# A change to a kernel

A Trainium2 kernel in raw Bass. Each change is traced through the code before it is run; then its result is given, and at the end why.

## The inputs

The reference program's inputs, by name, type and shape:

~~~text
r_bottom_output: float32 [512, 128]
ids: int32 [512, 26]
tbl_0: float32 [1000, 128]
tbl_1: float32 [125000, 128]
tbl_2: float32 [1250, 128]
tbl_3: float32 [1250, 128]
tbl_4: float32 [1250, 128]
tbl_5: float32 [1250, 128]
tbl_6: float32 [1000, 128]
tbl_7: float32 [1250, 128]
tbl_8: float32 [1250, 128]
tbl_9: float32 [1250, 128]
tbl_10: float32 [12500, 128]
tbl_11: float32 [1000, 128]
tbl_12: float32 [12500, 128]
tbl_13: float32 [1250, 128]
tbl_14: float32 [1000, 128]
tbl_15: float32 [1250, 128]
tbl_16: float32 [1000, 128]
tbl_17: float32 [12500, 128]
tbl_18: float32 [1000, 128]
tbl_19: float32 [1250, 128]
tbl_20: float32 [1000, 128]
tbl_21: float32 [12500, 128]
tbl_22: float32 [12500, 128]
tbl_23: float32 [1250, 128]
tbl_24: float32 [1000, 128]
tbl_25: float32 [12500, 128]
W_top1: float32 [479, 512]
b_top1: float32 [512]
W_top2: float32 [512, 256]
b_top2: float32 [256]
W_top3: float32 [256, 1]
~~~

## The kernel

This version passes the check below.

~~~python
from contextlib import ExitStack
import concourse.bass as bass
from concourse import mybir
F32 = mybir.dt.float32
F32R = mybir.dt.float32r
I32 = mybir.dt.int32
ALU = mybir.AluOpType
ACT = mybir.ActivationFunctionType
ROWS = [1000, 125000, 1250, 1250, 1250, 1250, 1000, 1250, 1250, 1250, 12500, 1000, 12500,
        1250, 1000, 1250, 1000, 12500, 1000, 1250, 1000, 12500, 12500, 1250, 1000, 12500]
TABLES = len(ROWS)
P = 128
Q = 32
NQ = P // Q
BATCH = 512
BLOCKS = BATCH // P
D = 128
FEATS = TABLES + 1
ONEHOT = [f for f in range(TABLES) if ROWS[f] == min(ROWS)][:8]
GATHERED = [f for f in range(TABLES) if f not in ONEHOT]
VCH = 8
VROWS = min(ROWS) // VCH
ORDER = [0] + [1 + f for f in ONEHOT] + [1 + f for f in GATHERED]
DENSE = 1 + len(ONEHOT)
ACT_CODES = 1
TPT = 4
WIDE = len(GATHERED) % TPT
TILES = len(GATHERED) // TPT
SPAN = P // TPT // NQ
SPANS = Q // SPAN
GATHERS = WIDE + SPANS * TILES
PART = {"a": range(0, TILES // 2), "b": range(TILES // 2, TILES)}
KPAIR = (FEATS - 1) // 2
PAIRS = FEATS * KPAIR
KS = [(1, 6), (6, 10), (10, 14)]
ZCH = 3
ZROWS = PAIRS // ZCH
H1, H2 = 512, 256
N1, N2 = H1 // P, H2 // P
BANK = 512
GPB = SPAN // 2
def pair_rows():
    rows = []
    for k in range(1, KPAIR + 1):
        for f in range(FEATS):
            a, b = sorted((ORDER[f], ORDER[(f + k) % FEATS]))
            rows.append(a * FEATS - a * (a + 1) // 2 + b - a - 1)
    return rows
def build(nc, ids_gather, row_base, ids_onehot, bottom, table_rows, onehot_tables, w1_pairs, w1_bottom, b1,
          w2, b2, w3, out):
    with ExitStack() as ctx:
        def sb(name, shape, dt=F32):
            return ctx.enter_context(nc.sbuf_tensor(name, shape, dt))
        def psum(name, shape):
            return ctx.enter_context(nc.psum_tensor(name, shape, F32))
        def sem(name):
            return ctx.enter_context(nc.semaphore(name))
        NK = len(ONEHOT)
        ids_g = sb("ids_g", [P, BLOCKS * GATHERS], I32)
        base_sb = sb("base_sb", [P, BLOCKS * GATHERS], I32)
        rows_g = sb("rows_g", [P, BLOCKS * GATHERS], I32)
        ids_o = sb("ids_o", [NK, BATCH], I32)
        bottom_sb = sb("bottom_sb", [P, BLOCKS, D])
        w1p_sb = sb("w1p_sb", [ZROWS, ZCH, H1])
        w1b_sb = sb("w1b_sb", [P, H1])
        w2_sb = sb("w2_sb", [P, N1, H2])
        w3_sb = sb("w3_sb", [P, N2])
        b1_sb = sb("b1_sb", [P, N1])
        b2_sb = sb("b2_sb", [P, N2])
        ident = sb("ident", [P, P])
        first_ids = sb("first_ids", [VROWS, BATCH], I32)
        ids_r = sb("ids_r", [NK, BATCH], F32R)
        pick = sb("pick", [NK, NK, VROWS], F32R)
        ids_all = sb("ids_all", [VROWS, NK, BATCH])
        table = sb("table", [VROWS, NK, VCH, D])
        row_i = sb("row_i", [VROWS, VCH], I32)
        row_of = sb("row_of", [VROWS, VCH])
        minus_row = sb("minus_row", [VROWS, VCH])
        distance = sb("distance", [VROWS, BATCH])
        high = [sb(f"high{i}", [VROWS, VCH, D], F32R) for i in range(2)]
        low = [sb(f"low{i}", [VROWS, VCH, D], F32R) for i in range(2)]
        onehot = [sb(f"onehot{i}", [VROWS, VCH, BATCH], F32R) for i in range(2)]
        denseT = sb("denseT", [P, DENSE, BATCH])
        emb = sb("emb", [P, GATHERS, D])
        featT = sb("featT", [P, Q, NQ, Q])
        gram = sb("gram", [P, Q, FEATS])
        gramT = sb("gramT", [P, FEATS + KPAIR, Q])
        pairs = sb("pairs", [P, PAIRS])
        pairsT = sb("pairsT", [ZROWS, ZCH, P])
        h1T = sb("h1T", [P, N1, P])
        h2T = sb("h2T", [P, N2, P])
        y_sb = sb("y_sb", [1, BATCH])
        psT = {"a": psum("psTa", [P, 4, P]), "b": psum("psTb", [P, 4, P])}
        psG = [psum(f"psG{i}", [P, 2, BANK]) for i in range(2)]
        psZ = psum("psZ", [P, 4, P])
        psM = psum("psM", [P, 4, P])
        ids_in = sem("ids_in")
        first_ids_in = sem("first_ids_in")
        onehot_ids_in = sem("onehot_ids_in")
        ids_r_ready = sem("ids_r_ready")
        pick_ready = sem("pick_ready")
        spread_done = sem("spread_done")
        spread_out = sem("spread_out")
        bottom_in = sem("bottom_in")
        weights_in = sem("weights_in")
        table_in = [sem(f"table_in{k}") for k in range(NK)]
        rows_ready = sem("rows_ready")
        ident_zero = sem("ident_zero")
        ident_ready = sem("ident_ready")
        iota_done = sem("iota_done")
        row_of_ready = sem("row_of_ready")
        pad_ready = sem("pad_ready")
        high_ready = sem("high_ready")
        low_ready = sem("low_ready")
        onehot_dve = sem("onehot_dve")
        onehot_act = sem("onehot_act")
        distance_ready = sem("distance_ready")
        lookup_done = sem("lookup_done")
        lookup_out = sem("lookup_out")
        bottomT_done = sem("bottomT_done")
        bottomT_ready = sem("bottomT_ready")
        gathered = [sem(f"gathered{k}") for k in range(GATHERS)]
        transposed = {g: sem(f"transposed_{g}") for g in PART}
        feat_in = {g: sem(f"feat_in_{g}") for g in PART}
        wide_transposed = sem("wide_transposed")
        wide_in = sem("wide_in")
        dense_in = sem("dense_in")
        gram_done = sem("gram_done")
        gram_act = sem("gram_act")
        gram_dve = sem("gram_dve")
        gramT_ready = sem("gramT_ready")
        pairs_act = sem("pairs_act")
        pairs_dve = sem("pairs_dve")
        pairsT_done = sem("pairsT_done")
        pairsT_act = sem("pairsT_act")
        pairsT_dve = sem("pairsT_dve")
        h1_done = sem("h1_done")
        h1_act = sem("h1_act")
        h1_dve = sem("h1_dve")
        h2_done = sem("h2_done")
        h2_ready = sem("h2_ready")
        y_done = sem("y_done")
        y_ready = sem("y_ready")
        out_written = sem("out_written")
        WEIGHT_DMAS = 6
        def spread_psum(k):
            return (psZ, psM)[k % 2][0:VROWS].rearrange("p a b -> p (a b)")
        def gram_block(span, j):
            return psG[span % 2][Q * j:Q * (j + 1), :, 0:GPB * NQ * FEATS].rearrange(
                "p b (i s) -> p b i s", i=GPB)[:, :, :, j * FEATS:(j + 1) * FEATS]
        def gram_to(span, j):
            return gram[Q * j:Q * (j + 1), span * SPAN:(span + 1) * SPAN, :].rearrange(
                "p (b i) g -> p b i g", b=2)
        def feat_to(span, part):
            lo = DENSE + WIDE + TPT * PART[part].start
            hi = DENSE + WIDE + TPT * PART[part].stop
            return featT[:, span * SPAN:(span + 1) * SPAN, :, lo:hi].rearrange("p i j f -> p (i j) f")
        def feat_from(part):
            return psT[part][:, 0:len(PART[part]), :].rearrange("p q (f s) -> p s (q f)", f=TPT)
        def dense_from(t, span):
            return denseT[:, :, bass.ts(t, P)].rearrange("p f (j i) -> p i j f", j=NQ)[
                :, span * SPAN:(span + 1) * SPAN]
        def band(k0, k1):
            return bass.AP(gramT, k0 * Q, [[(FEATS + KPAIR) * Q, P], [Q, k1 - k0], [Q + 1, FEATS]])
        def pairs_to(k0, k1):
            return pairs[:, (k0 - 1) * FEATS:(k1 - 1) * FEATS].rearrange("p (k f) -> p k f", f=FEATS)
        block = ctx.enter_context(nc.Block())
        @block.sync
        def _(sp):
            sp.dma_start(ids_g[:], ids_gather).then_inc(ids_in, 16)
            sp.dma_start(base_sb[:], row_base).then_inc(ids_in, 16)
            sp.dma_start(first_ids[:], ids_onehot[0:1, :].to_broadcast([VROWS, BATCH])).then_inc(first_ids_in, 16)
            sp.dma_start(ids_o[:], ids_onehot).then_inc(onehot_ids_in, 16)
            for k in range(NK):
                if k >= 2:
                    sp.wait_ge(high_ready, k - 1)
                sp.dma_start(table[:, k], onehot_tables[k].rearrange("(p c) d -> p c d", c=VCH))\
                    .then_inc(table_in[k], 16)
                if k == 1:
                    sp.dma_start(bottom_sb[:], bottom.rearrange("(t p) d -> p t d", p=P)).then_inc(bottom_in, 16)
            sp.wait_ge(high_ready, NK)
            sp.dma_start(w1b_sb[:], w1_bottom).then_inc(weights_in, 16)
            sp.dma_start(w1p_sb[:], w1_pairs.rearrange("(c p) n -> p c n", c=ZCH)).then_inc(weights_in, 16)
            sp.dma_start(w2_sb[:], w2.rearrange("(c p) n -> p c n", c=N1)).then_inc(weights_in, 16)
            sp.dma_start(b1_sb[:], b1).then_inc(weights_in, 16)
            sp.dma_start(b2_sb[:], b2).then_inc(weights_in, 16)
            sp.dma_start(w3_sb[:], w3).then_inc(weights_in, 16)
            sp.wait_ge(y_ready, BLOCKS)
            sp.dma_start(out, y_sb[:]).then_inc(out_written, 16)
            sp.wait_ge(out_written, 16)
        @block.gpsimd
        def _(pool):
            nc.gpsimd.iota(row_i[:], pattern=[[1, VCH]], base=0, channel_multiplier=VCH).then_inc(iota_done, 1)
            nc.gpsimd.memset(ident[:], 0.0).then_inc(ident_zero, 1)
            pool.wait_ge(ident_zero, 1)
            nc.gpsimd.affine_select(out=ident[:], in_=ident[:], compare_op=ALU.not_equal, fill=1.0, base=0,
                                    pattern=[[-1, P]], channel_multiplier=1).then_inc(ident_ready, 1)
            pool.wait_ge(rows_ready, 1)
            def gather(t, k):
                if t > 0:
                    pool.wait_ge(gathered[k], 16 * t)
                col = t * GATHERS + k
                nc.gpsimd.indirect_dma_start(
                    out=emb[:, k, :], out_offset=None, in_=table_rows[:],
                    in_offset=bass.IndirectOffsetOnAxis(ap=rows_g[:, col:col + 1], axis=0),
                ).then_inc(gathered[k], 16)
            for t in range(BLOCKS):
                if t > 0:
                    pool.wait_ge(wide_transposed, t)
                for k in range(WIDE):
                    gather(t, k)
                for s in range(SPANS):
                    for part in PART:
                        if t > 0:
                            pool.wait_ge(transposed[part], SPANS * (t - 1) + s + 1)
                        for q in PART[part]:
                            gather(t, WIDE + s * TILES + q)
        @block.tensor
        def _(pe):
            def lookup(k):
                if k >= 2:
                    pe.wait_ge(lookup_out, k - 1)
                pe.wait_ge(high_ready, k + 1)
                for c in range(VCH):
                    if c < VCH - ACT_CODES:
                        pe.wait_ge(onehot_dve, k * (VCH - ACT_CODES) + c + 1)
                    else:
                        pe.wait_ge(onehot_act, k * ACT_CODES + c - (VCH - ACT_CODES) + 1)
                    nc.tensor.matmul(psG[k % 2][:, 0, :], high[k % 2][:, c, :], onehot[k % 2][:, c, :],
                                     start=(c == 0), stop=False)
                pe.wait_ge(low_ready, k + 1)
                for c in range(VCH):
                    last = nc.tensor.matmul(psG[k % 2][:, 0, :], low[k % 2][:, c, :], onehot[k % 2][:, c, :],
                                            start=False, stop=(c == VCH - 1))
                last.then_inc(lookup_done, 1)
            def transposes(t, s, first=False):
                for part in PART:
                    if not first:
                        pe.wait_ge(feat_in[part], SPANS * t + s)
                    if part == "a" and (s == 1 or s == 0 and first):
                        pe.wait_ge(wide_in, t + 1)
                    for n, q in enumerate(PART[part]):
                        k = WIDE + s * TILES + q
                        pe.wait_ge(gathered[k], 16 * t + 16)
                        last = nc.tensor.transpose(psT[part][:, n, :], emb[:, k, :], ident[:])
                    last.then_inc(transposed[part], 1)
            def wide_transposes(t):
                if isinstance(t, int) and t == 0:
                    pe.wait_ge(bottomT_ready, 1)
                else:
                    pe.wait_ge(feat_in["a"], SPANS * t + 1)
                for k in range(WIDE):
                    pe.wait_ge(gathered[k], 16 * t + 16)
                    last = nc.tensor.transpose(psT["a"][:, k, :], emb[:, k, :], ident[:])
                last.then_inc(wide_transposed, 1)
            def gram_products(t, s):
                for part in PART:
                    pe.wait_ge(feat_in[part], SPANS * t + s + 1)
                pe.wait_ge(wide_in, t + 1)
                pe.wait_ge(dense_in, SPANS * t + s + 1)
                for n in range(SPAN):
                    i = s * SPAN + n
                    col = n % GPB * NQ * FEATS
                    last = nc.tensor.matmul(
                        psG[s % 2][:, n // GPB, col:col + NQ * FEATS],
                        featT[:, i, :, :], featT[:, i, :, 0:FEATS], start=True, stop=True)
                last.then_inc(gram_done, 1)
            def taken_out(spans):
                pe.wait_ge(gram_act, spans)
                pe.wait_ge(gram_dve, spans)
            def pair_transposes(b):
                for c in range(ZCH):
                    if c == 0:
                        pe.wait_ge(pairs_dve, 2 * b + 1)
                    elif c == 1:
                        pe.wait_ge(pairs_act, b + 1)
                    else:
                        pe.wait_ge(pairs_dve, 2 * b + 2)
                    dst = psM[0:ZROWS, 0, :] if c == 2 else psZ[0:ZROWS, c, :]
                    last = nc.tensor.transpose(dst, pairs[:, c * ZROWS:(c + 1) * ZROWS], ident[:])
                    if c > 0:
                        last.then_inc(pairsT_done, 1)
            def layer1_bottom(b, n):
                nc.tensor.matmul(psG[n // 2][:, n % 2, 0:P], w1b_sb[:, n * P:(n + 1) * P],
                                 denseT[:, 0, bass.ts(b, P)], start=True, stop=False)
            def layer1_pairs(b):
                pe.wait_ge(pairsT_dve, b + 1)
                pe.wait_ge(pairsT_act, b + 1)
                for n in range(N1):
                    for c in range(ZCH):
                        last = nc.tensor.matmul(psG[n // 2][:, n % 2, 0:P], w1p_sb[:, c, n * P:(n + 1) * P],
                                                pairsT[:, c, :], start=False, stop=(c == ZCH - 1))
                    last.then_inc(h1_done, 1)
            def layer2(b):
                for c in range(N1):
                    if c % 2 == 0:
                        pe.wait_ge(h1_act, 2 * b + c // 2 + 1)
                    else:
                        pe.wait_ge(h1_dve, 2 * b + c // 2 + 1)
                    for m in range(N2):
                        last = nc.tensor.matmul((psM if m == 0 else psZ)[:, 0, :], w2_sb[:, c, m * P:(m + 1) * P],
                                                h1T[:, c, :], start=(c == 0), stop=(c == N1 - 1))
                        if c == N1 - 1:
                            last.then_inc(h2_done, 1)
            def layer3(b):
                pe.wait_ge(h2_ready, b + 1)
                for c in range(N2):
                    last = nc.tensor.matmul(psM[0:1, 1, :], w3_sb[:, c:c + 1], h2T[:, c, :],
                                            start=(c == 0), stop=(c == N2 - 1))
                last.then_inc(y_done, 1)
            pe.wait_ge(ids_r_ready, 1)
            pe.wait_ge(pick_ready, 1)
            for k in range(1, NK):
                if k >= 3:
                    pe.wait_ge(spread_out, k - 2)
                nc.tensor.matmul(spread_psum(k), pick[:, k, :], ids_r[:], start=True, stop=True)\
                    .then_inc(spread_done, 1)
            for k in range(NK):
                lookup(k)
                if k == 0:
                    pe.wait_ge(bottom_in, 16)
                    pe.wait_ge(ident_ready, 1)
                    for b in range(BLOCKS):
                        last = nc.tensor.transpose(psT["b"][:, b, :], bottom_sb[:, b, :], ident[:])
                    last.then_inc(bottomT_done, 1)
                elif k == 1:
                    wide_transposes(0)
                    transposes(0, 0, first=True)
                elif k <= SPANS:
                    transposes(0, k - 1)
            pe.wait_ge(pad_ready, 1)
            pe.wait_ge(lookup_out, NK)
            gram_products(0, 0)
            gram_products(0, 1)
            taken_out(1)
            gram_products(0, 2)
            transposes(1, 0)
            taken_out(2)
            gram_products(0, 3)
            wide_transposes(1)
            transposes(1, 1)
            pe.wait_ge(weights_in, 16 * WEIGHT_DMAS)
            def block_steps(t, last):
                taken_out(SPANS * t - 1)
                gram_products(t, 0)
                pair_transposes(t - 1)
                taken_out(SPANS * t)
                gram_products(t, 1)
                transposes(t, 2)
                taken_out(SPANS * t + 2)
                for n in range(N1):
                    layer1_bottom(t - 1, n)
                layer1_pairs(t - 1)
                pe.wait_ge(h1_act, 2 * t - 1)
                pe.wait_ge(h1_dve, 2 * t - 1)
                gram_products(t, 2)
                transposes(t, 3)
                if not last:
                    transposes(t + 1, 0)
                pe.wait_ge(h1_act, 2 * t)
                pe.wait_ge(h1_dve, 2 * t)
                gram_products(t, 3)
                if not last:
                    wide_transposes(t + 1)
                layer2(t - 1)
                if not last:
                    transposes(t + 1, 1)
                layer3(t - 1)
            with nc.tensor.Fori(1, BLOCKS - 1) as t:
                block_steps(t, False)
            block_steps(BLOCKS - 1, True)
            last_block = BLOCKS - 1
            taken_out(SPANS * BLOCKS - 1)
            layer1_bottom(last_block, 0)
            layer1_bottom(last_block, 1)
            taken_out(SPANS * BLOCKS)
            layer1_bottom(last_block, 2)
            layer1_bottom(last_block, 3)
            pair_transposes(last_block)
            layer1_pairs(last_block)
            layer2(last_block)
            layer3(last_block)
        @block.scalar
        def _(act):
            def split_high(k):
                if k >= 2:
                    act.wait_ge(lookup_done, k - 1)
                act.wait_ge(table_in[k], 16)
                nc.scalar.activation(high[k % 2][:], table[:, k], ACT.Copy).then_inc(high_ready, 1)
            def lookup_to_sbuf(k):
                act.wait_ge(lookup_done, k + 1)
                nc.scalar.activation(denseT[:, 1 + k, :], psG[k % 2][:, 0, :], ACT.Copy).then_inc(lookup_out, 1)
            def encode(k):
                act.wait_ge(row_of_ready, 2)
                if k == 0:
                    act.wait_ge(first_ids_in, 16)
                else:
                    act.wait_ge(spread_out, k)
                source = first_ids[:] if k == 0 else ids_all[:, k, :]
                for n in range(ACT_CODES):
                    c = VCH - ACT_CODES + n
                    if k + n > 0:
                        act.wait_ge(onehot_act, k * ACT_CODES + n)
                    nc.scalar.activation(distance[:], source, ACT.Abs, bias=minus_row[:, c:c + 1])\
                        .then_inc(distance_ready, 1)
                    act.wait_ge(distance_ready, k * ACT_CODES + n + 1)
                    nc.scalar.activation(onehot[k % 2][:, c, :], distance[:], ACT.Relu, scale=-1.0, bias=1.0)\
                        .then_inc(onehot_act, 1)
            def fill_wide(t):
                act.wait_ge(wide_transposed, t + 1)
                nc.scalar.activation(
                    featT[:, :, :, DENSE:DENSE + WIDE].rearrange("p i j f -> p (i j) f"),
                    psT["a"][:, 0:WIDE, :].rearrange("p f s -> p s f"), ACT.Copy).then_inc(wide_in, 1)
            def fill_dense(t, s):
                nc.scalar.activation(featT[:, s * SPAN:(s + 1) * SPAN, :, 0:DENSE], dense_from(t, s), ACT.Copy)\
                    .then_inc(dense_in, 1)
            def fill_gathered(t, s, part):
                act.wait_ge(transposed[part], SPANS * t + s + 1)
                nc.scalar.activation(feat_to(s, part), feat_from(part), ACT.Copy).then_inc(feat_in[part], 1)
            def take_gram(t, s):
                act.wait_ge(gram_done, SPANS * t + s + 1)
                nc.scalar.activation(gram_to(s, 0), gram_block(s, 0), ACT.Copy)
                nc.scalar.activation(gram_to(s, 1), gram_block(s, 1), ACT.Copy).then_inc(gram_act, 1)
            def pick_pairs(b):
                act.wait_ge(gramT_ready, b + 1)
                nc.scalar.activation(pairs_to(*KS[1]), band(*KS[1]), ACT.Copy).then_inc(pairs_act, 1)
            def pairsT_to_sbuf(b):
                act.wait_ge(pairsT_done, 2 * b + 2)
                nc.scalar.activation(pairsT[:, 2, :], psM[0:ZROWS, 0, :], ACT.Copy).then_inc(pairsT_act, 1)
            def relu1(b):
                for n in range(0, N1, 2):
                    act.wait_ge(h1_done, N1 * b + n + 1)
                    nc.scalar.activation(h1T[:, n, :], psG[n // 2][:, n % 2, 0:P], ACT.Relu,
                                         bias=b1_sb[:, n:n + 1]).then_inc(h1_act, 1)
            def relu2(b):
                for m in range(N2):
                    act.wait_ge(h2_done, N2 * b + m + 1)
                    last = nc.scalar.activation(h2T[:, m, :], (psM if m == 0 else psZ)[:, 0, :], ACT.Relu,
                                                bias=b2_sb[:, m:m + 1])
                last.then_inc(h2_ready, 1)
            def y_to_sbuf(b):
                act.wait_ge(y_done, b + 1)
                nc.scalar.activation(y_sb[:, bass.ts(b, P)], psM[0:1, 1, :], ACT.Copy).then_inc(y_ready, 1)
            def spread_to_sbuf(k):
                act.wait_ge(spread_done, k)
                nc.scalar.activation(ids_all[:, k, :], spread_psum(k), ACT.Copy).then_inc(spread_out, 1)
            act.wait_ge(ident_ready, 1)
            nc.scalar.activation(pick[:], ident[0:NK, 0:NK].unsqueeze(2).to_broadcast([NK, NK, VROWS]), ACT.Copy)\
                .then_inc(pick_ready, 1)
            for k in range(1, 3):
                spread_to_sbuf(k)
            split_high(0)
            encode(0)
            for k in range(3, 5):
                spread_to_sbuf(k)
            split_high(1)
            encode(1)
            for k in range(5, NK):
                spread_to_sbuf(k)
            for k in range(NK):
                lookup_to_sbuf(k)
                if k + 2 < NK:
                    split_high(k + 2)
                    encode(k + 2)
                if k == 0:
                    act.wait_ge(bottomT_done, 1)
                    nc.scalar.activation(denseT[:, 0, :], psT["b"][:].rearrange("p b s -> p (b s)"), ACT.Copy)\
                        .then_inc(bottomT_ready, 1)
                elif k <= SPANS:
                    if k == 1:
                        fill_wide(0)
                    fill_gathered(0, k - 1, "a")
                    fill_gathered(0, k - 1, "b")
            act.wait_ge(lookup_out, NK)
            for s in range(SPANS):
                fill_dense(0, s)
            take_gram(0, 0)
            take_gram(0, 1)
            take_gram(0, 2)
            fill_dense(1, 0)
            fill_gathered(1, 0, "b")
            take_gram(0, 3)
            fill_wide(1)
            fill_dense(1, 1)
            fill_gathered(1, 1, "b")
            pick_pairs(0)
            act.wait_ge(weights_in, 16 * WEIGHT_DMAS)
            def block_steps(t, last):
                take_gram(t, 0)
                pairsT_to_sbuf(t - 1)
                take_gram(t, 1)
                fill_dense(t, 2)
                fill_gathered(t, 2, "b")
                relu1(t - 1)
                take_gram(t, 2)
                fill_dense(t, 3)
                fill_gathered(t, 3, "b")
                if not last:
                    fill_dense(t + 1, 0)
                    fill_gathered(t + 1, 0, "b")
                take_gram(t, 3)
                if not last:
                    fill_wide(t + 1)
                relu2(t - 1)
                if not last:
                    fill_dense(t + 1, 1)
                    fill_gathered(t + 1, 1, "b")
                y_to_sbuf(t - 1)
                pick_pairs(t)
            with nc.scalar.Fori(1, BLOCKS - 1) as t:
                block_steps(t, False)
            block_steps(BLOCKS - 1, True)
            last_block = BLOCKS - 1
            pairsT_to_sbuf(last_block)
            relu1(last_block)
            relu2(last_block)
            y_to_sbuf(last_block)
        @block.vector
        def _(dve):
            def encode(k):
                if k == 0:
                    dve.wait_ge(first_ids_in, 16)
                else:
                    dve.wait_ge(spread_out, k)
                if k >= 2:
                    dve.wait_ge(lookup_done, k - 1)
                source = first_ids[:] if k == 0 else ids_all[:, k, :]
                for c in range(VCH - ACT_CODES):
                    nc.vector.tensor_scalar(onehot[k % 2][:, c, :], source, row_of[:, c:c + 1], None,
                                            ALU.is_equal).then_inc(onehot_dve, 1)
            def split_low(k):
                dve.wait_ge(high_ready, k + 1)
                dve.wait_ge(table_in[k], 16)
                nc.vector.tensor_tensor(low[k % 2][:], table[:, k], high[k % 2][:].bitcast(F32), ALU.subtract)\
                    .then_inc(low_ready, 1)
            def fill_gathered(t, s, part):
                dve.wait_ge(transposed[part], SPANS * t + s + 1)
                nc.vector.tensor_copy(feat_to(s, part), feat_from(part)).then_inc(feat_in[part], 1)
            def take_gram(t, s):
                dve.wait_ge(gram_done, SPANS * t + s + 1)
                nc.vector.tensor_copy(gram_to(s, 2), gram_block(s, 2))
                nc.vector.tensor_copy(gram_to(s, 3), gram_block(s, 3)).then_inc(gram_dve, 1)
            def transpose_gram(b):
                dve.wait_ge(gram_act, SPANS * b + SPANS)
                dve.wait_ge(gram_dve, SPANS * b + SPANS)
                nc.vector.transpose(gramT[:, 0:FEATS, :], gram[:].rearrange("p i g -> p g i"))
                nc.vector.transpose(gramT[:, FEATS:, :], gram[:, :, 0:KPAIR].rearrange("p i g -> p g i"))\
                    .then_inc(gramT_ready, 1)
            def pick_pairs(b):
                dve.wait_ge(gramT_ready, b + 1)
                nc.vector.tensor_copy(pairs_to(*KS[0]), band(*KS[0])).then_inc(pairs_dve, 1)
                nc.vector.tensor_copy(pairs_to(*KS[2]), band(*KS[2])).then_inc(pairs_dve, 1)
            def pairsT_to_sbuf(b):
                dve.wait_ge(pairsT_done, 2 * b + 1)
                nc.vector.tensor_copy(pairsT[:, 0:2, :], psZ[0:ZROWS, 0:2, :]).then_inc(pairsT_dve, 1)
            def relu1(b):
                for n in range(1, N1, 2):
                    dve.wait_ge(h1_done, N1 * b + n + 1)
                    nc.vector.tensor_scalar(h1T[:, n, :], psG[n // 2][:, n % 2, 0:P], b1_sb[:, n:n + 1], 0.0,
                                            ALU.add, ALU.max).then_inc(h1_dve, 1)
            dve.wait_ge(iota_done, 1)
            nc.vector.tensor_copy(row_of[:], row_i[:]).then_inc(row_of_ready, 1)
            nc.vector.tensor_scalar(minus_row[:], row_i[:], -1.0, None, ALU.mult).then_inc(row_of_ready, 1)
            dve.wait_ge(row_of_ready, 2)
            dve.wait_ge(ids_in, 32)
            nc.vector.tensor_tensor(rows_g[:], ids_g[:], base_sb[:], ALU.add).then_inc(rows_ready, 1)
            dve.wait_ge(onehot_ids_in, 16)
            nc.vector.tensor_copy(ids_r[:], ids_o[:]).then_inc(ids_r_ready, 1)
            for k in range(NK):
                encode(k)
                split_low(k)
                if k == 0:
                    nc.vector.memset(featT[:, :, :, FEATS:Q], 0.0).then_inc(pad_ready, 1)
            take_gram(0, 0)
            take_gram(0, 1)
            take_gram(0, 2)
            fill_gathered(1, 0, "a")
            take_gram(0, 3)
            transpose_gram(0)
            pick_pairs(0)
            fill_gathered(1, 1, "a")
            dve.wait_ge(weights_in, 16 * WEIGHT_DMAS)
            def block_steps(t, last):
                take_gram(t, 0)
                pairsT_to_sbuf(t - 1)
                take_gram(t, 1)
                fill_gathered(t, 2, "a")
                relu1(t - 1)
                take_gram(t, 2)
                fill_gathered(t, 3, "a")
                if not last:
                    fill_gathered(t + 1, 0, "a")
                take_gram(t, 3)
                transpose_gram(t)
                pick_pairs(t)
                if not last:
                    fill_gathered(t + 1, 1, "a")
            with nc.vector.Fori(1, BLOCKS - 1) as t:
                block_steps(t, False)
            block_steps(BLOCKS - 1, True)
            last_block = BLOCKS - 1
            pairsT_to_sbuf(last_block)
            relu1(last_block)
def kernel(**inputs):
    import numpy as _np
    import concourse.bacc as _bacc
    from concourse import mybir as _mybir
    from concourse.bass_utils import run_bass_kernel_spmd as _run
    x = {name: _np.ascontiguousarray(a) for name, a in inputs.items()}
    ids, w1 = x["ids"], x["W_top1"]
    wide = ids[:, GATHERED[:WIDE]].reshape(BLOCKS, NQ, Q, WIDE).transpose(2, 1, 0, 3).reshape(P, BLOCKS, WIDE)
    tiles = ids[:, GATHERED[WIDE:]].reshape(BLOCKS, NQ, SPANS, SPAN, TILES, TPT).transpose(5, 3, 1, 0, 2, 4)
    starts = _np.cumsum([0] + [ROWS[f] for f in GATHERED])[:-1].astype(ids.dtype)
    wide_base = _np.broadcast_to(starts[:WIDE], wide.shape)
    tile_base = _np.broadcast_to(starts[WIDE:].reshape(TILES, TPT).T[:, None, None, None, None, :], tiles.shape)
    ids_gather, row_base = (_np.concatenate([w, n.reshape(P, BLOCKS, SPANS * TILES)], axis=2)
                            for w, n in ((wide, tiles), (wide_base, tile_base)))
    laid = {
        "ids_gather": ids_gather.reshape(P, -1),
        "row_base": row_base.reshape(P, -1),
        "ids_onehot": ids[:, ONEHOT].T,
        "bottom": x["r_bottom_output"],
        "table_rows": _np.concatenate([x[f"tbl_{f}"] for f in GATHERED]),
        "w1_pairs": w1[_np.array(pair_rows())],
        "w1_bottom": w1[PAIRS:],
        "b1": x["b_top1"].reshape(N1, P).T,
        "w2": x["W_top2"],
        "b2": x["b_top2"].reshape(N2, P).T,
        "w3": x["W_top3"].reshape(N2, P).T,
    }
    for f in ONEHOT:
        laid[f"table_{f}"] = x[f"tbl_{f}"]
    laid = {name: _np.ascontiguousarray(a) for name, a in laid.items()}
    nc = _bacc.Bacc("TRN2", target_bir_lowering=False, num_devices=1)
    aps = {name: nc.dram_tensor(name, a.shape, _mybir.dt.from_np(a.dtype), kind="ExternalInput").ap()
           for name, a in laid.items()}
    out = nc.dram_tensor("y", (1, BATCH), _mybir.dt.float32, kind="ExternalOutput").ap()
    build(nc, aps["ids_gather"], aps["row_base"], aps["ids_onehot"], aps["bottom"], aps["table_rows"],
          [aps[f"table_{f}"] for f in ONEHOT], aps["w1_pairs"], aps["w1_bottom"], aps["b1"], aps["w2"],
          aps["b2"], aps["w3"], out)
    r = _run(nc, [laid], core_ids=[0])
    return r.results[0]["y"].reshape(BATCH, 1)
~~~

## The check

Each version is built for the chip and then run in the instruction-level simulator with its race detector on. The run must end, and the outputs must be finite and agree with the reference within bounds. A version can fail by a data race, a semaphore race, a deadlock, NaN or inf, wrong values, a read of memory that it has not written, or a refusal by the build. The simulator fills memory that was never written with NaN and refuses most reads of bytes that still belong to an earlier tile. The race detector takes semaphore waits and drains, with what follows from them, as order. Queue order serves between TensorE's matmuls and transposes, except in the row-tile case below; on another engine it does not order a compute instruction's write after an earlier compute instruction's read, whatever the distance. It also counts as data races, when nothing orders them, two engines on one PSUM bank and 32-partition quadrant, reads included; two matmuls from different row tiles of one tiling mode into one bank and quadrant; and two Pool instructions in which different Q7 cores both read or both write the same 16 partitions, the cores being counted from each operand's start partition. A wait on an engine's compute instruction covers its earlier compute instructions. Most reads of SBUF or PSUM bytes last written under another tensor's name are refused, padding included.

## Change 1, to the kernel above

~~~diff
--- before.py
+++ after.py
@@ -21,10 +21,10 @@
 VCH = 8
 VROWS = min(ROWS) // VCH
 ORDER = [0] + [1 + f for f in ONEHOT] + [1 + f for f in GATHERED]
-DENSE = 1 + len(ONEHOT)
 ACT_CODES = 1
 TPT = 4
 WIDE = len(GATHERED) % TPT
+DENSE = 1 + len(ONEHOT) + WIDE
 TILES = len(GATHERED) // TPT
 SPAN = P // TPT // NQ
 SPANS = Q // SPAN
@@ -56,6 +56,7 @@
         def sem(name):
             return ctx.enter_context(nc.semaphore(name))
         NK = len(ONEHOT)
+        SPREAD_BANKS = 4
         ids_g = sb("ids_g", [P, BLOCKS * GATHERS], I32)
         base_sb = sb("base_sb", [P, BLOCKS * GATHERS], I32)
         rows_g = sb("rows_g", [P, BLOCKS * GATHERS], I32)
@@ -144,7 +145,8 @@
         out_written = sem("out_written")
         WEIGHT_DMAS = 6
         def spread_psum(k):
-            return (psZ, psM)[k % 2][0:VROWS].rearrange("p a b -> p (a b)")
+            return (psZ[0:VROWS].rearrange("p a b -> p (a b)"), psM[0:VROWS].rearrange("p a b -> p (a b)"),
+                    psG[0][0:VROWS, 1, :], psG[1][0:VROWS, 1, :])[k % SPREAD_BANKS]
         def gram_block(span, j):
             return psG[span % 2][Q * j:Q * (j + 1), :, 0:GPB * NQ * FEATS].rearrange(
                 "p b (i s) -> p b i s", i=GPB)[:, :, :, j * FEATS:(j + 1) * FEATS]
@@ -152,8 +154,8 @@
             return gram[Q * j:Q * (j + 1), span * SPAN:(span + 1) * SPAN, :].rearrange(
                 "p (b i) g -> p b i g", b=2)
         def feat_to(span, part):
-            lo = DENSE + WIDE + TPT * PART[part].start
-            hi = DENSE + WIDE + TPT * PART[part].stop
+            lo = DENSE + TPT * PART[part].start
+            hi = DENSE + TPT * PART[part].stop
             return featT[:, span * SPAN:(span + 1) * SPAN, :, lo:hi].rearrange("p i j f -> p (i j) f")
         def feat_from(part):
             return psT[part][:, 0:len(PART[part]), :].rearrange("p q (f s) -> p s (q f)", f=TPT)
@@ -205,7 +207,7 @@
                     in_offset=bass.IndirectOffsetOnAxis(ap=rows_g[:, col:col + 1], axis=0),
                 ).then_inc(gathered[k], 16)
             for t in range(BLOCKS):
-                if t > 0:
+                if t > 0 and WIDE:
                     pool.wait_ge(wide_transposed, t)
                 for k in range(WIDE):
                     gather(t, k)
@@ -237,17 +239,17 @@
                 for part in PART:
                     if not first:
                         pe.wait_ge(feat_in[part], SPANS * t + s)
-                    if part == "a" and (s == 1 or s == 0 and first):
+                    if part == "a" and s == (0 if first else 1) and WIDE:
                         pe.wait_ge(wide_in, t + 1)
                     for n, q in enumerate(PART[part]):
                         k = WIDE + s * TILES + q
                         pe.wait_ge(gathered[k], 16 * t + 16)
                         last = nc.tensor.transpose(psT[part][:, n, :], emb[:, k, :], ident[:])
                     last.then_inc(transposed[part], 1)
-            def wide_transposes(t):
-                if isinstance(t, int) and t == 0:
-                    pe.wait_ge(bottomT_ready, 1)
-                else:
+            def wide_transposes(t, first=False):
+                if not WIDE:
+                    return
+                if not first:
                     pe.wait_ge(feat_in["a"], SPANS * t + 1)
                 for k in range(WIDE):
                     pe.wait_ge(gathered[k], 16 * t + 16)
@@ -256,7 +258,6 @@
             def gram_products(t, s):
                 for part in PART:
                     pe.wait_ge(feat_in[part], SPANS * t + s + 1)
-                pe.wait_ge(wide_in, t + 1)
                 pe.wait_ge(dense_in, SPANS * t + s + 1)
                 for n in range(SPAN):
                     i = s * SPAN + n
@@ -283,10 +284,10 @@
             def layer1_bottom(b, n):
                 nc.tensor.matmul(psG[n // 2][:, n % 2, 0:P], w1b_sb[:, n * P:(n + 1) * P],
                                  denseT[:, 0, bass.ts(b, P)], start=True, stop=False)
-            def layer1_pairs(b):
+            def layer1_pairs(b, parts):
                 pe.wait_ge(pairsT_dve, b + 1)
                 pe.wait_ge(pairsT_act, b + 1)
-                for n in range(N1):
+                for n in parts:
                     for c in range(ZCH):
                         last = nc.tensor.matmul(psG[n // 2][:, n % 2, 0:P], w1p_sb[:, c, n * P:(n + 1) * P],
                                                 pairsT[:, c, :], start=False, stop=(c == ZCH - 1))
@@ -310,21 +311,26 @@
                 last.then_inc(y_done, 1)
             pe.wait_ge(ids_r_ready, 1)
             pe.wait_ge(pick_ready, 1)
-            for k in range(1, NK):
-                if k >= 3:
-                    pe.wait_ge(spread_out, k - 2)
+            def spread(k):
+                if k > SPREAD_BANKS:
+                    pe.wait_ge(spread_out, k - SPREAD_BANKS)
                 nc.tensor.matmul(spread_psum(k), pick[:, k, :], ids_r[:], start=True, stop=True)\
                     .then_inc(spread_done, 1)
+            for k in range(1, 1 + SPREAD_BANKS):
+                spread(k)
             for k in range(NK):
                 lookup(k)
                 if k == 0:
+                    for later in range(1 + SPREAD_BANKS, NK):
+                        spread(later)
                     pe.wait_ge(bottom_in, 16)
                     pe.wait_ge(ident_ready, 1)
                     for b in range(BLOCKS):
                         last = nc.tensor.transpose(psT["b"][:, b, :], bottom_sb[:, b, :], ident[:])
                     last.then_inc(bottomT_done, 1)
                 elif k == 1:
-                    wide_transposes(0)
+                    pe.wait_ge(bottomT_ready, 1)
+                    wide_transposes(0, first=True)
                     transposes(0, 0, first=True)
                 elif k <= SPANS:
                     transposes(0, k - 1)
@@ -335,9 +341,9 @@
             taken_out(1)
             gram_products(0, 2)
             transposes(1, 0)
+            wide_transposes(1)
             taken_out(2)
             gram_products(0, 3)
-            wide_transposes(1)
             transposes(1, 1)
             pe.wait_ge(weights_in, 16 * WEIGHT_DMAS)
             def block_steps(t, last):
@@ -347,21 +353,24 @@
                 taken_out(SPANS * t)
                 gram_products(t, 1)
                 transposes(t, 2)
-                taken_out(SPANS * t + 2)
-                for n in range(N1):
-                    layer1_bottom(t - 1, n)
-                layer1_pairs(t - 1)
+                for half in range(2):
+                    taken_out(SPANS * t + 1 + half)
+                    for n in (2 * half, 2 * half + 1):
+                        layer1_bottom(t - 1, n)
+                    layer1_pairs(t - 1, (2 * half, 2 * half + 1))
+                if not last:
+                    transposes(t, 3)
                 pe.wait_ge(h1_act, 2 * t - 1)
                 pe.wait_ge(h1_dve, 2 * t - 1)
                 gram_products(t, 2)
-                transposes(t, 3)
-                if not last:
+                if last:
+                    transposes(t, 3)
+                else:
                     transposes(t + 1, 0)
+                    wide_transposes(t + 1)
                 pe.wait_ge(h1_act, 2 * t)
                 pe.wait_ge(h1_dve, 2 * t)
                 gram_products(t, 3)
-                if not last:
-                    wide_transposes(t + 1)
                 layer2(t - 1)
                 if not last:
                     transposes(t + 1, 1)
@@ -376,8 +385,9 @@
             taken_out(SPANS * BLOCKS)
             layer1_bottom(last_block, 2)
             layer1_bottom(last_block, 3)
+            pe.wait_ge(y_ready, last_block)
             pair_transposes(last_block)
-            layer1_pairs(last_block)
+            layer1_pairs(last_block, range(N1))
             layer2(last_block)
             layer3(last_block)
         @block.scalar
@@ -407,11 +417,13 @@
                     nc.scalar.activation(onehot[k % 2][:, c, :], distance[:], ACT.Relu, scale=-1.0, bias=1.0)\
                         .then_inc(onehot_act, 1)
             def fill_wide(t):
-                act.wait_ge(wide_transposed, t + 1)
-                nc.scalar.activation(
-                    featT[:, :, :, DENSE:DENSE + WIDE].rearrange("p i j f -> p (i j) f"),
-                    psT["a"][:, 0:WIDE, :].rearrange("p f s -> p s f"), ACT.Copy).then_inc(wide_in, 1)
+                if WIDE:
+                    act.wait_ge(wide_transposed, t + 1)
+                    nc.scalar.activation(denseT[:, DENSE - WIDE:, bass.ts(t, P)], psT["a"][:, 0:WIDE, :], ACT.Copy)\
+                        .then_inc(wide_in, 1)
             def fill_dense(t, s):
+                if WIDE:
+                    act.wait_ge(wide_in, t + 1)
                 nc.scalar.activation(featT[:, s * SPAN:(s + 1) * SPAN, :, 0:DENSE], dense_from(t, s), ACT.Copy)\
                     .then_inc(dense_in, 1)
             def fill_gathered(t, s, part):
@@ -447,18 +459,19 @@
             act.wait_ge(ident_ready, 1)
             nc.scalar.activation(pick[:], ident[0:NK, 0:NK].unsqueeze(2).to_broadcast([NK, NK, VROWS]), ACT.Copy)\
                 .then_inc(pick_ready, 1)
-            for k in range(1, 3):
-                spread_to_sbuf(k)
+            spread_to_sbuf(1)
+            spread_to_sbuf(2)
             split_high(0)
             encode(0)
-            for k in range(3, 5):
-                spread_to_sbuf(k)
+            spread_to_sbuf(3)
             split_high(1)
             encode(1)
-            for k in range(5, NK):
-                spread_to_sbuf(k)
+            spread_to_sbuf(4)
             for k in range(NK):
                 lookup_to_sbuf(k)
+                if k == 0:
+                    for later in range(5, NK):
+                        spread_to_sbuf(later)
                 if k + 2 < NK:
                     split_high(k + 2)
                     encode(k + 2)
@@ -477,12 +490,12 @@
             take_gram(0, 0)
             take_gram(0, 1)
             take_gram(0, 2)
+            fill_gathered(1, 0, "b")
+            fill_wide(1)
             fill_dense(1, 0)
-            fill_gathered(1, 0, "b")
             take_gram(0, 3)
-            fill_wide(1)
+            fill_gathered(1, 1, "b")
             fill_dense(1, 1)
-            fill_gathered(1, 1, "b")
             pick_pairs(0)
             act.wait_ge(weights_in, 16 * WEIGHT_DMAS)
             def block_steps(t, last):
@@ -492,21 +505,26 @@
                 fill_dense(t, 2)
                 fill_gathered(t, 2, "b")
                 relu1(t - 1)
-                take_gram(t, 2)
                 fill_dense(t, 3)
-                fill_gathered(t, 3, "b")
-                if not last:
+                if last:
+                    take_gram(t, 2)
+                    fill_gathered(t, 3, "b")
+                else:
+                    fill_gathered(t, 3, "b")
+                    take_gram(t, 2)
+                    fill_gathered(t + 1, 0, "b")
+                    fill_wide(t + 1)
                     fill_dense(t + 1, 0)
-                    fill_gathered(t + 1, 0, "b")
                 take_gram(t, 3)
-                if not last:
-                    fill_wide(t + 1)
                 relu2(t - 1)
                 if not last:
+                    fill_gathered(t + 1, 1, "b")
                     fill_dense(t + 1, 1)
-                    fill_gathered(t + 1, 1, "b")
+                if last:
+                    pick_pairs(t)
                 y_to_sbuf(t - 1)
-                pick_pairs(t)
+                if not last:
+                    pick_pairs(t)
             with nc.scalar.Fori(1, BLOCKS - 1) as t:
                 block_steps(t, False)
             block_steps(BLOCKS - 1, True)
@@ -586,9 +604,12 @@
                 take_gram(t, 1)
                 fill_gathered(t, 2, "a")
                 relu1(t - 1)
-                take_gram(t, 2)
-                fill_gathered(t, 3, "a")
-                if not last:
+                if last:
+                    take_gram(t, 2)
+                    fill_gathered(t, 3, "a")
+                else:
+                    fill_gathered(t, 3, "a")
+                    take_gram(t, 2)
                     fill_gathered(t + 1, 0, "a")
                 take_gram(t, 3)
                 transpose_gram(t)
@@ -608,7 +629,7 @@
     from concourse.bass_utils import run_bass_kernel_spmd as _run
     x = {name: _np.ascontiguousarray(a) for name, a in inputs.items()}
     ids, w1 = x["ids"], x["W_top1"]
-    wide = ids[:, GATHERED[:WIDE]].reshape(BLOCKS, NQ, Q, WIDE).transpose(2, 1, 0, 3).reshape(P, BLOCKS, WIDE)
+    wide = ids[:, GATHERED[:WIDE]].reshape(BLOCKS, P, WIDE).transpose(1, 0, 2)
     tiles = ids[:, GATHERED[WIDE:]].reshape(BLOCKS, NQ, SPANS, SPAN, TILES, TPT).transpose(5, 3, 1, 0, 2, 4)
     starts = _np.cumsum([0] + [ROWS[f] for f in GATHERED])[:-1].astype(ids.dtype)
     wide_base = _np.broadcast_to(starts[:WIDE], wide.shape)
~~~

### Trace

1. The diff, hunk by hunk.
- Constants: `DENSE` goes from 9 to 11. With 8 one-hot and 18 gathered tables, `WIDE` = 2, `TILES` = 4, `SPAN` = 8, `SPANS` = 4, `GATHERS` = 18. `denseT` grows to [128, 11, 512].
- `SPREAD_BANKS` = 4; `spread_psum` adds `psG[0]` bank 1 and `psG[1]` bank 1.
- `feat_to`: bounds rewritten.
- Pool: `wide_transposed` wait also guarded by `WIDE`.
- PE: wide waits, `wide_transposes`, `gram_products` without `wide_in`, `layer1_pairs(b, parts)`, split spreads, reordered transposes, layer 1 in halves, new wait on `y_ready`.
- ACT: `fill_wide` goes to `denseT`; `fill_dense` waits on `wide_in`; spreads, fills, `take_gram`, `pick_pairs` reordered.
- DVE: `fill_gathered(t, 3, "a")` before `take_gram(t, 2)`.
- Host: `wide` layout.

2. Space. `denseT` grows by 2 × 2048 = 4096 bytes per partition. The large tensors (`table` 32768, `onehot` 32768, `denseT` 22528, `ids_all`, `featT`, `high` and `low` 16384 each) and the rest sum to about 191100 bytes. About 208 KiB (212992) is usable, as the Trainium skill's SBUF page states, so it fits. PSUM stays at 1+1+4+1+1 = 8 banks.

3. Feature indices. `feat_to` gives 11..18 for "a" and 19..26 for "b", the same as 9+2+4·start before. Wide features sit at 9 and 10 of `denseT`, the places of the first two gathered tables in `ORDER`. Does the sample order match? `wide` is now `reshape(BLOCKS, P, WIDE).transpose(1, 0, 2)`, so partition p of block t is sample 128t+p. The transpose puts that sample in column p, and `denseT[:, DENSE - WIDE:, bass.ts(t, P)]` stores it there. `dense_from` splits the column as (j i), as for the bottom feature. `wide_base` broadcasts to (P, BLOCKS, WIDE), and the tiles reshape to match both. Values agree. The copy is [128, 2, 128] to [128, 2, 128], PSUM to SBUF on ScalarE, which is legal.

4. Spread slots. k%4: k=1 psM, 2 psG[0] bank 1, 3 psG[1] bank 1, 4 psZ, 5 psM, 6 psG[0] bank 1, 7 psG[1] bank 1. Reuse waits for `spread_out` ≥ k−4: 1, 2, 3. Does a lookup collide? `lookup` writes `psG[k % 2][:, 0, :]`, which is bank 0; each middle index is 2 KiB, one bank. The PSUM page of the Trainium skill limits both `first_mm` clearing and collisions to the bank, so neither reaches across. Reads cover partitions 0..124, exactly what M=125 wrote.

5. Can the split spreads deadlock? `lookup(0)` needs `high_ready` 1, `onehot_dve` 7, `onehot_act` 1 and `low_ready` 1, none of which needs k>4. ACT runs spreads 1, 2, encode(0), 3, encode(1), 4, then waits `lookup_done` 1. PE then issues 5, 6, 7 with `spread_out` already able to reach 3. ACT copies 5..7 after `lookup_to_sbuf(0)`. DVE encode(5) waits `spread_out` 5, behind nothing circular. Before `gram_products(0, 0)` takes both psG banks, PE waits `lookup_out` ≥ 8, whose increment follows every ACT spread copy. Closed.

6. Who writes wide data before `fill_dense`? `fill_wide(0)` runs at k=1 after `wide_transposed` 1. `fill_dense(0, s)` waits `wide_in` ≥ 1 after `lookup_out` ≥ 8, so all 11 features are present. Block 1: `fill_wide(1)` precedes `fill_dense(1, 0)`. In the loop `fill_wide(t + 1)` precedes `fill_dense(t + 1, 0)`, and spans 2, 3 of t find `wide_in` ≥ t+1 met. `gram_products` waits `dense_in` ≥ 4t+s+1, which now implies the wide copy, so the removed wait carried nothing further.

7. psT["a"] traffic. PE t=1: `transposes(1, 3)`, then `transposes(2, 0)` at `feat_in` ≥ 8, then `wide_transposes(2)` at `feat_in["a"]` ≥ 9 (DVE has read span 0), then `transposes(2, 1)` at `wide_in` ≥ 3 (ACT has read). Prologue: `wide_transposes(1)` waits 5, and `transposes(1, 1)` waits `wide_in` 2. First block: `bottomT_ready` is waited in the caller before `transposes(0, 0, first=True)` overwrites psTb, and part "a" waits `wide_in` 1. Bank sharing between DVE and ACT is ordered through PE each time.

8. featT overwrites. DVE and ACT now fill span 3 of t before `take_gram(t, 2)`. Has the product (t−1, 3) finished reading? Both engines passed `take_gram(t-1, 3)`, waiting `gram_done` ≥ 4t. For span 0 of t+1, `take_gram(t, 2)` waits 4t+3, past product (t, 0). For span 1, `take_gram(t, 3)` precedes. Span 2 was covered in the previous block.

9. Loop progress, t=1. PE: gram(1,0), pair transposes, gram(1,1), transposes(1,2), `taken_out(5)`, psG[0] layer 1, `taken_out(6)`, psG[1] layer 1, transposes(1,3). ACT supplies `gram_act` 5, pairsT, `gram_act` 6, fills, relu1 (`h1_done` 1 and 3), dense(1,3), gathered (1,3), then take_gram(1,2). DVE matches: its relu1 takes `h1_done` 2 and 4. transposes(1,3) needs `feat_in` 7, filled before relu1. gram(1,2) then waits `h1_act` 1 and `h1_dve` 1, freeing psG[0]; gram(1,3) waits 2 and 2. wide_transposes(2) needs DVE's fill(2,0,a), which follows `gram_done` 7 and PE's transposes(2,0). ACT's `fill_wide(2)` needs that, and precedes take_gram(1,3); PE does not need take_gram(1,3) before gram(1,3) is issued. Layer 2, transposes(2,1) and layer 3 meet relu2, the fills and y in order. Pool's gathers for block t depend only on block t−1 transposes. The t=3 trip keeps transposes(3,3) after gram(3,2) on PE and the fills after `take_gram(3, 2)` on both readers. No cycle.

10. Layer 1 halves. `taken_out(4t+1)` proves gram(t,0) has left psG[0]; `4t+2` proves gram(t,1) has left psG[1]. Each n has its own bank, opened by `start=True` and continued without start, so no group clears another. relu1 reads a bank only after its `h1_done`, while PE writes other banks.

11. psM at the end. In the loop `y_to_sbuf(t-1)` precedes `pick_pairs(t)`, so the c=1 wait on `pairs_act` covers the psM read before c=2 writes psM. In the last block the pick comes first: does the final pair transpose race with y_to_sbuf(2)? `pe.wait_ge(y_ready, last_block)` demands 3, reached exactly by blocks 0, 1, 2. PE has already issued layer3(2), so no deadlock. psZ at c=0 is guarded because `layer3` waited `h2_ready`, after relu2 read psZ.

12. Early last pick. ACT overwrites its part of `pairs` after `pairsT_to_sbuf(2)` waited `pairsT_done` ≥ 6, so PE's reads are over. `gramT` and `gram` overwrites stay behind `gram_act` ≥ 4t+4 and `gramT_ready`. h2T: relu2(3) follows y_to_sbuf(2), which waited `y_done` 3.

13. Weighing. No fault was found. The riskiest new accesses are the last pair transpose into psM beside ACT's y read, closed by `pe.wait_ge(y_ready, last_block)`, and the spreads in psG bank 1, closed by `pe.wait_ge(lookup_out, NK)`. The forecast is a pass.

Verdict before the run: it passes the check (chance of passing: 92 in 100).

### Result

The version passed the check.

## Why change 1 passed

A near version failed with a data race:

~~~text
PsumBankConflict: PSUM bank conflict (core 0): PE WRITE(psM) and the earlier Activation READ(psM) both use PSUM bank 7, partitions 0-31, and nothing orders them: the earlier instruction is Activation instruction #92 and engine PE is only synchronized with Activation instructions through #91.
Prior Instruction I-1376 : ACT Activation out=[dt.float32@y_sb_set:R[Activation_tmp_1374][[512, 1], [1, 128]]] in=[dt.float32@psM_set+128:[[512, 1], [1, 128]], 0, 1, 0] func=ActivationFunctionType.Copy  update:S[y_ready]++1
[cut]
~~~

From that version to this one:

~~~diff
--- before.py
+++ after.py
@@ -386,4 +386,5 @@
             layer1_bottom(last_block, 2)
             layer1_bottom(last_block, 3)
+            pe.wait_ge(y_ready, last_block)
             pair_transposes(last_block)
             layer1_pairs(last_block, range(N1))
@@ -520,6 +521,9 @@
                     fill_gathered(t + 1, 1, "b")
                     fill_dense(t + 1, 1)
-                pick_pairs(t)
+                if last:
+                    pick_pairs(t)
                 y_to_sbuf(t - 1)
+                if not last:
+                    pick_pairs(t)
             with nc.scalar.Fori(1, BLOCKS - 1) as t:
                 block_steps(t, False)
~~~

In this case `psM` is shared. `layer3(t - 1)` writes `psM[0:1, 1, :]`, ACT's `y_to_sbuf(t - 1)` reads it, and the next `pair_transposes` writes `psM[0:ZROWS, 0, :]`: other columns, same bank, same quadrant 0-31. Just before that write PE waits only for `pairs_dve` and `pairs_act`.

The near version ran `pick_pairs(t)` before `y_to_sbuf(t - 1)`. The `pairs_act` increment therefore covered ACT only up to the pick. The message fits this: PE is synchronized through #91, and the y read, which updates `y_ready`, is #92. The PE instruction is cut. The register-held `y_sb` address points to the looped y read, so the writer is likely the next block's c = 2 transpose.

Inside the loop this version puts the y read first, so `pe.wait_ge(pairs_act, b + 1)` covers it before c = 2 writes. The last block keeps the pick first. There `pe.wait_ge(y_ready, last_block)` demands 3, which the y reads of blocks 0, 1 and 2 give. Layer 3 of block 2 is already issued, so the wait can be met.

The deciding rule is the check's: two engines on one PSUM bank and quadrant need an order, reads included. The message applies it. The PSUM page of the Trainium skill calls such overlap a real collision.

On a chip. No chip run of this version is shown, and a pass in the simulator leaves that open.

The trace in hindsight. The forecast was right. Step 11 decided it: it names both protections, the y read ahead of the pick in the loop and the wait for 3 at the end, and the near run failed where they were absent.

Step 2 is false in "`high` and `low` 16384 each": each list of two tiles takes 8192 bytes, 16384 together. Its total of 191100 recounts correctly with that.

Step 9 is false in "depend only on block t−1 transposes": Pool also runs `pool.wait_ge(gathered[k], 16 * t)`. That wait is met by block t−1's own gathers, so no cycle follows. Its "the fills after `take_gram(3, 2)`" holds only for the gathered fills: ACT issues `fill_dense(3, 3)` before that take, also in the last block. That fill overwrites what product (2, 3) read, and `take_gram(2, 3)` has already waited for it, so no race follows.

The pass settles, for the checker, the doubts over split spreads, wide features through `denseT`, and the early span 3 fills.

To carry over. When a pick or copy that signals PE is moved across another ACT read of a PSUM bank PE will rewrite, check which reads its increment still covers. Do this separately for the loop body and for the peeled last block.
